# A change to a kernel

A Trainium2 kernel in Tile. Each change is traced through the code before it is run; then its result is given, and at the end why.

## The inputs

From the reference program:

~~~python
kernel_name = 'mk_gnn_resnorm_d1_gnn_128_55a191'
def setup_inputs(seed: int = 0):
    np.random.seed(seed)
    _w = jnp.asarray
    def _rec_inputs():
        import jax
        import jax.numpy as jnp
        _gk = jax.random.key(seed)
        x = -1.785e-05 + 0.08841 * jax.random.normal(jax.random.fold_in(_gk, 1), (50000, 128), jnp.float32)
        _s = jax.random.randint(jax.random.fold_in(_gk, 2), (400000,), 0, 50000, jnp.int32)
        _d = jax.random.randint(jax.random.fold_in(_gk, 3), (400000,), 0, 50000, jnp.int32)
        _loop = jnp.arange(50000, dtype=jnp.int32)
        src = jnp.concatenate([_s, _d, _loop])
        dst = jnp.concatenate([_d, _s, _loop])
        _o = jnp.argsort(dst, stable=True)
        src = src[_o]
        dst = dst[_o]
        edge_type_16 = jax.random.randint(jax.random.fold_in(_gk, 12), (850000,), 0, 16, jnp.int32)
        return x, src, dst, edge_type_16
    x, src, dst, edge_type_16 = _rec_inputs()
    def _L0_gnn_setup():
        import jax, jax.numpy as jnp
        import numpy as np
        N_ENT = 50000
        N_REL = 16
        N_BASES = 8
        H_DIM = 128
        N_EDGES = 800000
        def _rgcn_layer(h, src, dst, rel, basis, w_comp, loop_w, bias):
            W = jnp.einsum('rb,bio->rio', w_comp, basis)
            seg = dst.astype(jnp.int32) * N_REL + rel.astype(jnp.int32)
            agg = jax.ops.segment_sum(h[src], seg, num_segments=N_ENT * N_REL)
            agg = agg.reshape(N_ENT, N_REL, -1)
            msg = jnp.einsum('nri,rio->no', agg, W)
            out = msg + h @ loop_w + bias
            return jax.nn.relu(out)
        key = jax.random.key(seed)
        ks = jax.random.split(key, 12)
        s = 1.0 / np.sqrt(H_DIM)
        inp = {'entity_emb': jax.random.normal(ks[0], (N_ENT, H_DIM), jnp.float32) * s, 'basis1': jax.random.normal(ks[1], (N_BASES, H_DIM, H_DIM), jnp.float32) * s, 'w_comp1': jax.random.normal(ks[2], (N_REL, N_BASES), jnp.float32) * (1.0 / np.sqrt(N_BASES)), 'loop_w1': jax.random.normal(ks[3], (H_DIM, H_DIM), jnp.float32) * s, 'bias1': jnp.zeros((H_DIM,), jnp.float32), 'basis2': jax.random.normal(ks[4], (N_BASES, H_DIM, H_DIM), jnp.float32) * s, 'w_comp2': jax.random.normal(ks[5], (N_REL, N_BASES), jnp.float32) * (1.0 / np.sqrt(N_BASES)), 'loop_w2': jax.random.normal(ks[6], (H_DIM, H_DIM), jnp.float32) * s, 'bias2': jnp.zeros((H_DIM,), jnp.float32), 'src': jax.random.randint(ks[7], (N_EDGES,), 0, N_ENT, jnp.int32), 'dst': jax.random.randint(ks[8], (N_EDGES,), 0, N_ENT, jnp.int32), 'rel_type': jax.random.randint(ks[9], (N_EDGES,), 0, N_REL, jnp.int32)}
        return inp
    _L0_gnn_all = _L0_gnn_setup()
    _L0_gnn_in = {k: v for k, v in _L0_gnn_all.items() if k in ('basis1', 'w_comp1', 'loop_w1', 'bias1', 'basis2', 'w_comp2', 'loop_w2', 'bias2', )}
    del _L0_gnn_all
    return {
        "x": x,
        "src": src,
        "dst": dst,
        "edge_type_16": edge_type_16,
        "L0_gnn_basis1": _L0_gnn_in["basis1"],
        "L0_gnn_w_comp1": _L0_gnn_in["w_comp1"],
        "L0_gnn_loop_w1": _L0_gnn_in["loop_w1"],
        "L0_gnn_bias1": _L0_gnn_in["bias1"],
        "L0_gnn_basis2": _L0_gnn_in["basis2"],
        "L0_gnn_w_comp2": _L0_gnn_in["w_comp2"],
        "L0_gnn_loop_w2": _L0_gnn_in["loop_w2"],
        "L0_gnn_bias2": _L0_gnn_in["bias2"],
    }
~~~

## The kernel

This version passes the check below. Parts that the changes do not touch are left out, as marked.

~~~python
from contextlib import ExitStack
import concourse.bass as bass
import concourse.tile as tile
from concourse import mybir
from concourse._compat import with_exitstack
from concourse.bass import ds
F32 = mybir.dt.float32
I32 = mybir.dt.int32
BF16 = mybir.dt.bfloat16
U8 = mybir.dt.uint8
U16 = mybir.dt.uint16
AF = mybir.ActivationFunctionType
OP = mybir.AluOpType
AX = mybir.AxisListType
PSUM = bass.MemoryType.PSUM
DRAM = bass.MemoryType.DRAM
P = 128
EPR = 850000
ROW = 10
WN = 12
K = P // WN
S = K * WN
RUN = 672
HALF = K // 2
LIVE = HALF * P
BITS = 6
LK = 64
LBITS = 10
FETCH = 2
AT = 8
PER = 5
Q = AT // 2
BANK = 512
WEIGHTS = AT * PER * 8
BITS_AT_ONCE = BANK - WEIGHTS - WN
RING = 16
J = 4
NEAR = 128
BATCH = 4
LAG = BATCH + 3
EPS = 1e-5
def divisor(n, most):
    return max(d for d in range(1, most + 1) if n % d == 0)
@with_exitstack
def tile_rgcn_resnorm(
    ctx: ExitStack,
    tc: tile.TileContext,
    x: bass.AP,
    edges: bass.AP,
    row_last: bass.AP,
    basis1: bass.AP,
    w_comp1: bass.AP,
    loop_w1: bass.AP,
    bias1: bass.AP,
    basis2: bass.AP,
    w_comp2: bass.AP,
    loop_w2: bass.AP,
    bias2: bass.AP,
    out: bass.AP,
):
    nc = tc.nc
    N, D = x.shape
    NR, NB = w_comp1.shape
    E = edges.shape[1] // 3
    R, M = -(-E // RUN), E - N
    C = -(-M // (K * P))
    NG = -(-R // P)
    GN, NGR = J * P, -(-N // (J * P))
    T = P // NR // 2
    ROWS = list(range(0, 2 * C, P)) if 2 * C <= P else [0, *range(P - 8, 2 * C, P)]
    NP = NG * P * LIVE
    def needed(j):
        end = min(2 * C, ROWS[j + 1] if j + 1 < len(ROWS) else 2 * C) * LIVE
        return min(NG - 1, -(-(end + LIVE) * E // (M * RUN * P)) - 1) if j else 0
    assert D == P and N >= P and edges.shape[0] == 1 and AT * NR == P and PER * NB * WN <= BANK and AT * PER * NB == WEIGHTS and PER == HALF and S <= P and C >= 4 and M > 0 and N % C == 0 and N % J == 0 and J * D == BANK and C % BATCH == 1 and C > 4 * BATCH and RUN - LK // 2 == LIVE and 2 * C <= NG * P and N <= 1 << 16 and E % ROW == 0
    full, rest = divmod(N, P)
    U = divisor(full, 15)
    assert E < 1 << 24 and 2 * N < 1 << 24
    dram = ctx.enter_context(tc.tile_pool(name="dram", bufs=1, space=DRAM))
    H1 = dram.tile([N, D], F32, name="H1")
    FULL = dram.tile([2 * NP, 2], F32, name="FULL")
    REL = dram.tile([2 * C, LIVE], U8, name="REL")
    NL = -(-(N + LK) // GN) * GN
    LREL = dram.tile([2 * NL, 1], I32, name="LREL")
    consts = ctx.enter_context(tc.tile_pool(name="consts", bufs=1))
    ps_c = ctx.enter_context(tc.tile_pool(name="ps_c", bufs=1, space=PSUM))
    col = consts.tile([P, P], F32, name="col")
    nc.gpsimd.iota(col, pattern=[[1, P]], base=0, channel_multiplier=0, allow_small_or_imprecise_dtypes=True)
    part = consts.tile([P, 1], F32, name="part")
    nc.gpsimd.iota(part, pattern=[[0, 1]], base=0, channel_multiplier=1, allow_small_or_imprecise_dtypes=True)
    ident = consts.tile([P, P], F32, name="ident")
    nc.vector.tensor_scalar(ident, col, part, None, op0=OP.is_equal)
    fixed = ps_c.tile([P, BANK], F32, name="fixed")
    grid = fixed[:, WEIGHTS : WEIGHTS + WN]
    nc.vector.tensor_copy(grid, col[:, :WN])
    eps = consts.tile([P, 1], F32, name="eps")
    nc.vector.memset(eps, EPS)
    COMP, BASIS, LOOP, BIAS, EACH = [], [], [], [], []
    its_rel = consts.tile([P, 1], F32, name="its_rel")
    its_rel1 = consts.tile([P, 1], F32, name="its_rel1")
    def weighed():
        steps = consts.tile([P, AT - 1], F32, name="steps")
        nc.gpsimd.iota(
            steps, pattern=[[NR, AT - 1]], base=NR, channel_multiplier=0, allow_small_or_imprecise_dtypes=True
        )
        passed = consts.tile([P, AT - 1], F32, name="passed")
        nc.vector.tensor_scalar(passed, steps, part, None, op0=OP.is_le)
        its_tile = consts.tile([P, 1], F32, name="its_tile")
        nc.vector.tensor_reduce(its_tile, passed, AX.X, OP.add)
        nc.vector.scalar_tensor_tensor(its_rel, its_tile, float(-NR), part, op0=OP.mult, op1=OP.add)
        nc.vector.tensor_scalar(its_rel1, its_rel, 1.0, None, op0=OP.add)
        one_tile = consts.tile([P, AT], F32, name="one_tile")
        nc.vector.tensor_scalar(one_tile, col[:, :AT], its_tile, None, op0=OP.is_equal)
        for n, (basis, w_comp, loop_w, bias) in enumerate(
            ((basis1, w_comp1, loop_w1, bias1), (basis2, w_comp2, loop_w2, bias2))
        ):
            bs = consts.tile([P, NB, D], F32, name=f"basis{n}")
            nc.scalar.dma_start(bs, basis.rearrange("b i o -> i b o"))
            BASIS.append(bs)
            wc = consts.tile([P, NR, NB], F32, name=f"comp{n}")
            nc.scalar.dma_start(
                wc, bass.AP(tensor=w_comp.tensor, offset=w_comp.offset, ap=[[0, P], [NB, NR], [1, NB]])
            )
            COMP.append(wc)
            lw = consts.tile([P, D], F32, name=f"loop{n}")
            nc.scalar.dma_start(lw, loop_w)
            LOOP.append(lw)
            b = consts.tile([P, D], F32, name=f"bias{n}")
            nc.scalar.dma_start(b, bass.AP(tensor=bias.tensor, offset=bias.offset, ap=[[0, P], [1, D]]))
            BIAS.append(b)
            ec = consts.tile([P, NB], F32, name=f"ec{n}")
            nc.scalar.dma_start(
                ec, bass.AP(tensor=w_comp.tensor, offset=w_comp.offset, ap=[[0, AT], [NB, NR], [1, NB]])
            )
            each = consts.tile([P, AT, NB], F32, name=f"each{n}")
            nc.vector.tensor_tensor(
                each,
                ec[:, None, :].to_broadcast([P, AT, NB]),
                one_tile[:, :, None].to_broadcast([P, AT, NB]),
                op=OP.mult,
            )
            EACH.append(each)
    ps_a = ctx.enter_context(tc.tile_pool(name="ps_a", bufs=2, space=PSUM))
    ps_o = ctx.enter_context(tc.tile_pool(name="ps_o", bufs=2, space=PSUM))
    ps_b = ctx.enter_context(tc.tile_pool(name="ps_b", bufs=1, space=PSUM))
    ps_n = ctx.enter_context(tc.tile_pool(name="ps_n", bufs=2, space=PSUM))
    def gather(to, of, idx):
        return nc.gpsimd.indirect_dma_start(
            out=to, out_offset=None, in_=of, in_offset=bass.IndirectOffsetOnAxis(ap=idx, axis=0)
        )
    def turned(h, m, sb):
        tp = ps_o.tile([P, BANK], F32, name="po")
        nc.tensor.transpose(tp[:, :m], h, ident[:m, :m])
        hT = sb.tile([P, P], F32, name="hT")
        nc.scalar.copy(hT[:, :m], tp[:, :m])
        return hT[:, :m]
    def column(j, first, ap):
        return bass.AP(tensor=edges.tensor, offset=edges.offset + j * E + first, ap=ap)
    rows = [consts.tile([P, D], F32, name=f"g{i}") for i in range(RING)]
    src = consts.tile([P, 2 * C * HALF], I32, name="src")
    key = consts.tile([P, 2 * C * HALF], U8, name="key")
    node4 = consts.tile([P, C], F32, name="node4")
    which = consts.tile([P, C, J], U8, name="which")
    col4 = consts.tile([P, P], F32, name="col4")
    nc.gpsimd.iota(col4, pattern=[[J, P]], base=0, channel_multiplier=0, allow_small_or_imprecise_dtypes=True)
    first_of = consts.tile([1, C], F32, name="first_of")
    apart_by = consts.tile([P, 1], F32, name="apart_by")
    bad = consts.tile([1, 1], I32, name="bad")
    squares = consts.tile([P, NG], F32, name="squares")
    odd = consts.tile([P, 1], F32, name="odd")
    picked = consts.tile([P, 5 * NG + len(ROWS) + 2], F32, name="picked")
    ones = consts.tile([P, P], F32, name="ones")
    place = consts.tile([P, RUN], F32, name="place")
    bit = fixed[:, WEIGHTS + WN :].bitcast(I32)
    spread = [consts.tile([HALF, S], F32, name=f"spread{h}") for h in range(2)]
    within = consts.tile([P, 1], F32, name="within")
    odd_i = consts.tile([P, 1], I32, name="odd_i")
    nc.gpsimd.iota(odd_i, pattern=[[0, 1]], base=0, channel_multiplier=1)
    nc.vector.tensor_scalar(odd_i, odd_i, 1, None, op0=OP.bitwise_and)
    nc.vector.tensor_copy(odd, odd_i)
    nc.vector.tensor_scalar(apart_by, odd, float(NP), None, op0=OP.mult)
    nc.vector.memset(ones, 1.0)
    nc.gpsimd.iota(place, pattern=[[1, RUN]], base=0, channel_multiplier=0, allow_small_or_imprecise_dtypes=True)
    nc.vector.memset(squares, 0.0)
    nc.vector.memset(picked, 0.0)
    def set_up(pool):
        for h in range(2):
            nc.gpsimd.iota(
                spread[h],
                pattern=[[1, S]],
                base=-h * HALF * WN,
                channel_multiplier=-WN,
                allow_small_or_imprecise_dtypes=True,
            )
            ahead = pool.tile([HALF, S], F32, name="ahead")
            nc.vector.tensor_scalar(ahead, spread[h], 0.0, None, op0=OP.is_ge)
            nc.vector.scalar_tensor_tensor(spread[h], spread[h], float(WN), ahead, op0=OP.is_lt, op1=OP.mult)
        later = pool.tile([HALF, 1], F32, name="later")
        nc.vector.tensor_scalar(later, part[:HALF], float(HALF), None, op0=OP.add)
        po = ps_o.tile([P, BANK], F32, name="po")
        nc.tensor.matmul(po[:S, :1], spread[0], part[:HALF], start=True, stop=False)
        nc.tensor.matmul(po[:S, :1], spread[1], later, start=False, stop=True)
        nc.vector.scalar_tensor_tensor(within[:S], po[:S, :1], float(-WN), part[:S], op0=OP.mult, op1=OP.add)
        yield
        none = pool.tile([P, NL // P], I32, name="none")
        nc.vector.memset(none, 0)
        for h in range(2):
            nc.sync.dma_start(LREL[h * NL : (h + 1) * NL].rearrange("(p k) o -> p (k o)", p=P), none)
        yield
    def read(j, to, first, step, length):
        whole = max(0, min(P, (E - length - first) // step + 1))
        at = j * E + first
        if whole:
            nc.sync.dma_start(
                to[:whole], bass.AP(tensor=edges.tensor, offset=edges.offset + at, ap=[[step, whole], [1, length]])
            )
        for row in range(whole, P):
            left = min(E - first - row * step, length)
            if left > 0:
                nc.sync.dma_start(
                    to[row : row + 1, :left],
                    bass.AP(tensor=edges.tensor, offset=edges.offset + at + row * step, ap=[[left, 1], [1, left]]),
                )
    def closed_up(word, low, last, bits, wanted=None):
        for b in range(bits):
            step = 1 << b
            end = last - step
            if wanted is not None:
                end = min(end, wanted + (1 << bits) - (2 << b))
            for a in range(0, end, BITS_AT_ONCE):
                k = min(BITS_AT_ONCE, end - a)
                nc.vector.tensor_scalar(
                    bit[:, :k], word[:, a + step : a + step + k], 1 << low + b, None, op0=OP.bitwise_and
                )
                moved = nc.vector.copy_predicated(word[:, a : a + k], bit[:, :k], word[:, a + step : a + step + k])
            yield moved
    def runs(g, pool, asked):
        r0 = g * P
        m = min(P, R - r0)
        word = pool.tile([P, RUN], I32, name="word")
        d_i = pool.tile([P, RUN + 1], I32, name="d_i")
        r_i = pool.tile([P, RUN], I32, name="r_i")
# ... lines 243 to 250 left out
        s_i = pool.tile([P, RUN], I32, name="s_i")
# ... lines 252 to 258 left out
        first = pool.tile([P, 1], F32, name="run_first")
        nc.vector.tensor_copy(first, d_i[:, 0:1])
        k_f = pool.tile([P, RUN], F32, name="k_f")
        nc.vector.tensor_scalar(k_f, d_i[:, :RUN], first, None, op0=OP.subtract)
        filled = nc.scalar.copy(quarters[:, :, 3], r_i)
        loop = pool.tile([P, RUN], F32, name="loop_f")
        nc.vector.tensor_tensor(loop, d_i[:, 1:], d_i[:, :RUN], op=OP.subtract)
        nc.vector.scalar_tensor_tensor(quarters[:, :, 2], loop, 0.0, k_f, op0=OP.is_equal, op1=OP.mult)
        loops = pool.tile([P, 1], F32, name="loops")
        nc.vector.tensor_tensor(loops, d_i[:, RUN:], d_i[:, 0:1], op=OP.subtract)
        taken = pool.tile([P, 1], F32, name="taken")
        if ends:
            nc.vector.tensor_scalar(taken, part, float(m - 1), float(RUN), op0=OP.is_lt, op1=OP.mult)
            some = pool.tile([P, 1], F32, name="some")
# ... lines 273 to 279 left out
        to = pool.tile([P, 1], F32, name="to")
        nc.vector.scalar_tensor_tensor(to, part, float(RUN), first, op0=OP.mult, op1=OP.subtract)
        nc.vector.tensor_scalar(to, to, float(r0 * RUN), 0.0, op0=OP.add, op1=OP.max)
        to_i = pool.tile([P, 1], I32, name="to_i")
        nc.vector.scalar_tensor_tensor(to_i, to, float(NP - LIVE), apart_by, op0=OP.min, op1=OP.add)
        full = pool.tile([P, LIVE, 2], F32, name="full")
# ... lines 286 to 292 left out
        real = pool.tile([P, LIVE], F32, name="real")
        nc.vector.tensor_scalar(real, place[:, :LIVE], taken, None, op0=OP.is_lt)
        nc.vector.tensor_tensor(full[:, :, 0], halves[:, :LIVE, 0], real, op=OP.mult)
        both = pool.tile([P, LIVE], F32, name="both")
# ... lines 297 to 326 left out
        before = [ROWS[j + 1] for j in range(len(ROWS) - 1) if needed(j) < g]
# ... lines 328 to 335 left out
    def loops_of(g, pool, m, d_i, k_f, r_i, loop, loops, asked):
        word = pool.tile([P, RUN], I32, name="l_word")
# ... lines 338 to 344 left out
        rel = pool.tile([P, LK], I32, name="l_rel")
# ... lines 346 to 348 left out
        to = pool.tile([P, 1], I32, name="l_to")
# ... lines 350 to 359 left out
    def rows_of(j, pool):
        r0 = ROWS[j]
        m = (ROWS[j + 1] if j + 1 < len(ROWS) else 2 * C) - r0
        parts = [pool.tile([P, LIVE, 2], F32, name=name) for name in ("full", "parts")]
# ... lines 364 to 370 left out
        srcf = pool.tile([P, LIVE], F32, name="both")
        nc.vector.tensor_tensor(srcf[:m], parts[0][:m, :, 0], parts[1][:m, :, 0], op=OP.add)
        node = pool.tile([P, RUN], I32, name="word")[:, :LIVE]
# ... lines 374 to 376 left out
        def put(of, to):
            at = to[:, r0 * HALF : (r0 + m) * HALF].rearrange("e (r k) -> e k r", k=HALF)
            for k0 in range(0, HALF, BANK // P):
                n = min(BANK // P, HALF - k0)
                tp = ps_a.tile([P, BANK], F32, name="pa")
# ... lines 382 to 392 left out
        begin = pool.tile([P, HALF], F32, name="begin")
        tiles = halves[:m, :, 0].rearrange("p (k e) -> p k e", e=P)
        nc.vector.tensor_copy(begin[:m], tiles[:, :, 0])
        keyf = pool.tile([P, RUN], I32, name="l_word").bitcast(F32)[:, :LIVE]
# ... lines 397 to 402 left out
        if (r0 + m) * LIVE > M:
            last = pool.tile([P, 1], F32, name="last")
# ... lines 405 to 407 left out
            beyond = pool.tile([P, LIVE], F32, name="real")
# ... lines 409 to 412 left out
        rel8 = pool.tile([P, LIVE], U8, name="rel8")
# ... lines 414 to 418 left out
        po = ps_o.tile([P, BANK], F32, name="po")
        nc.tensor.transpose(po[:HALF, :m], begin[:m], ident[:m, :m])
        offs = pool.tile([HALF, P], F32, name="offs")
# ... lines 422 to 426 left out
        po = ps_o.tile([P, BANK], F32, name="po")
        for h in range(2):
            nc.tensor.matmul(po[:S, :cs], spread[h], half[:, :, h], start=h == 0, stop=h == 1)
        at_i = pool.tile([P, P // 2], I32, name="at_i")
        nc.vector.tensor_scalar(at_i[:S, :cs], po[:S, :cs], within[:S], None, op0=OP.add)
        j_i = pool.tile([P, P // 2], I32, name="j_i")
# ... lines 433 to 452 left out
    def count_up(pool):
        last = 5 * NG + len(ROWS)
        off = pool.tile([1, C], F32, name="off_all")
        even = pool.tile([1, C], F32, name="even")
# ... lines 457 to 474 left out
        pick = pool.tile([P, 2], F32, name="pick")
        nc.vector.tensor_reduce(pick[:, 0:1], squares, AX.X, OP.add)
        nc.vector.tensor_reduce(pick[:, 1:2], picked, AX.X, OP.add)
        total = ps_o.tile([P, BANK], F32, name="po")
        nc.tensor.matmul(total[:1, :2], ones[:, 0:1], pick, start=True, stop=True)
        off = pool.tile([1, 2], F32, name="off2")
# ... lines 481 to 485 left out
    def normed(t, k, m, to, sb):
        st = sb.tile([P, k, 6], F32, name="st")
        mv = sb.tile([P, k, 2], F32, name="mv")
# ... lines 489 to 491 left out
        sd = sb.tile([P, k], F32, name="sd")
        nc.scalar.activation(sd[:m], mv[:m, :, 1], AF.Sqrt, bias=eps[:m])
        yield
        rs = sb.tile([P, k], F32, name="rs")
        nc.vector.reciprocal(rs[:m], sd[:m])
        nm = sb.tile([P, k], F32, name="nm")
# ... lines 498 to 501 left out
    def chunked():
        with (
            tc.tile_pool(name="pr", bufs=1) as pr,
            tc.tile_pool(name="hp", bufs=2) as hp,
            tc.tile_pool(name="sb", bufs=3) as sb,
        ):
            def ks(c):
                return min(K, -(-M // P) - c * K)
            ALONE = C - BATCH - 1
            def nodes(g):
                return min(GN, N - g * GN) // J
            def first(g):
                return max(0, -(-(g * GN - NEAR) // (N // C)) - 1)
            def final(g):
                return min(C - 1, ((g + 1) * GN - 1 + NEAR) // (N // C))
            def of_group(of, g):
                return of[g * GN : g * GN + nodes(g) * J, :].rearrange("(p j) d -> p j d", j=J)
            def weights(c, n):
                m = min(AT, 2 * (C - c)) * NR
                rel = hp.tile([P, LIVE], U8, name="rel")
# ... lines 522 to 527 left out
                is_rel = hp.tile([P, LIVE], F32, name="is_rel", bufs=1)
# ... lines 529 to 541 left out
            def loop_weights(g, n):
                few = min(T, NGR - g)
                m = few * NR
                rel = hp.tile([P // 2, 2, GN], I32, name="lrel", bufs=1)
# ... lines 546 to 560 left out
                po = ps_o.tile([P, BANK], F32, name="po")
# ... lines 562 to 573 left out
                lw = hp.tile([P, J, T, NB], F32, name="lw")
                nc.scalar.copy(lw, of.rearrange("p j (t b) -> p j t b", b=NB))
                yield lw
            def from_itself(g, of, n):
                m = nodes(g)
                h = sb.tile([P, J, D], F32, name="h_own", bufs=1)
# ... lines 580 to 588 left out
                po = ps_o.tile([P, BANK], F32, name="po")
# ... lines 590 to 593 left out
                hT = sb.tile([P, J, P], F32, name="hT", bufs=2)
# ... lines 595 to 597 left out
                ls = sb.tile([P, J, D], F32, name="ls")
# ... lines 599 to 602 left out
                for j in range(J):
                    for b in range(0, NB, few):
                        hb = ps_o.tile([P, BANK], F32, name="po")
# ... lines 606 to 622 left out
            def slots(c, k, aT, n):
                for _ in range(NB):
                    yield
                ps = ps_o.tile([P, BANK], F32, name="po")
                for b in range(NB):
                    nc.tensor.matmul(
                        ps[: k * WN, :D], aT[:, b, : k * WN], BASIS[n][:, b, :], start=b == 0, stop=b == NB - 1
                    )
                yield spread_out(c, ps[:, :D])
            def spread_out(c, of):
                k = ks(c) * WN
                st = sb.tile([P, J, D], F32, name="slots", bufs=BATCH + 2)
                nc.vector.tensor_tensor(
                    st[:k],
                    of[:k, None, :].to_broadcast([k, J, D]),
                    which[:k, c, :, None].to_broadcast([k, J, D]),
                    op=OP.mult,
                )
                return st
            def slots_of_batch(c, aT, st, n):
                for _ in range(2):
                    yield
                ps = ps_b.tile([P, BANK], F32, name="pb")
# ... lines 646 to 651 left out
                by_slot = sb.tile([P, BATCH * S], F32, name="by_slot", bufs=1)
# ... lines 653 to 655 left out
                po = ps_b.tile([P, BANK], F32, name="pb")
# ... lines 657 to 665 left out
            def masks_of(c):
                k, masks = ks(c) * WN, []
                for g in range(NGR):
                    if first(g) <= c <= final(g):
                        own = sb.tile([P, P], F32, name=f"own{g % 2}", bufs=2)
                        nc.vector.tensor_scalar(
                            own[:k], col4[:k], node4[:k, c : c + 1], float(-g * GN), op0=OP.subtract, op1=OP.is_equal
                        )
                        masks.append((g, own[:k]))
                return masks
            def to_nodes(c, n):
                k, ended = ks(c) * WN, []
                of = st.pop(c)
                for g, own in masks.pop(c):
                    m = nodes(g)
                    if c == first(g):
                        sums[g] = ps_n.tile([P, BANK], F32, name="pn")
                        if n:
                            xw = xws[g] = sb.tile([P, J, D], F32, name="xw", bufs=2)
# ... lines 685 to 715 left out
            def done(steps):
                for _ in steps:
                    pass
# ... lines 719 to 751 left out
            for n, of in enumerate((x, H1)):
                aTs, st, hots, masks, sums, lss, xws, hTs, lws, ending = {}, {}, {}, {}, {}, {}, {}, {}, [], []
                by = hp.tile([P, NB + 1, D], F32, name="by", bufs=1)
                def hot_of(c, pm):
                    own = hp.tile([P, K, WN], BF16, name="own")
# ... lines 757 to 762 left out
                    hot = hp.tile([P, K, NB, WN], F32, name="hot", bufs=3)
# ... lines 764 to 770 left out
                def sum_up(c):
                    at = c % BATCH * S
                    for st[c] in slots(c, ks(c), aTs[c // BATCH][:, :, at : at + S], n):
                        yield
                def added_in(c):
                    if c < ALONE + 2:
                        return [c - LAG] if c >= LAG else []
                    at = ALONE + 2 - LAG + 2 * (c - ALONE - 2)
                    return [at, at + 1] if c < C else list(range(at, C))
                def own_of_all():
                    for g in range(NGR):
                        while now[0] < min(first(g) + LAG - 5, C - LAG - 2):
                            yield
                        if n == 0 and g % T == 0:
                            end = min(N, (g + T) * GN)
                            while stored[0] < min(NG, -(-(end + NEAR) * E // (N * RUN * P))):
                                next(coming)
                            loaded[0] = end
                        yield from from_itself(g, of, n)
                        made[0] = g + 1
                def add(c):
                    for g in to_nodes(c, n):
                        assert made[0] > g
                        ending.append(finish(g, n))
# ... lines 795 to 814 left out
                def fetch(t):
                    if t < tiles:
                        gather(rows[(n * tiles + t) % RING], of, src[:, t : t + 1])
                weigh = weights(0, n)
                next(weigh)
                now, made = [0], [0]
                owning = own_of_all()
                for c in range(C):
# ... lines 823 to 827 left out
                    if c == 0:
                        for t in range(RING):
                            fetch(t)
                        pm = next(weigh)
# ... lines 832 to 836 left out
                    if c % BATCH == 0:
                        aTs[c // BATCH] = hp.tile([P, NB, BATCH * S], F32, name="aT")
# ... lines 839 to 845 left out
                    for k in range(0, K, PER):
                        m = min(PER, ks(c) - k)
                        if m > 0:
                            pa = ps_a.tile([P, BANK], F32, name="pa")
                        for i in range(PER):
                            if i < m:
                                nc.tensor.matmul(
                                    pa[:, i * NB * WN : (i + 1) * NB * WN],
                                    rows[(n * tiles + c * K + k + i) % RING],
                                    hot[:, k + i].rearrange("e b w -> e (b w)"),
                                    start=True,
                                    stop=True,
                                )
                                fetch(c * K + k + i + RING)
                            if i == m - 1:
                                nc.scalar.copy(
# ... lines 862 to 890 left out
    def summed():
        L1 = dram.tile([N, D], F32, name="L1")
        L2 = dram.tile([N, D], F32, name="L2")
        with tc.tile_pool(name="io", bufs=2) as io, tc.tile_pool(name="sbf", bufs=2) as sb:
            before = io.tile([P, P], F32, name="before", bufs=1)
            nc.vector.tensor_scalar(before, col, part, None, op0=OP.is_lt)
            def components(rl, p, n):
                hot = sb.tile([P, ROW, NR], F32, name="hot")
# ... lines 899 to 904 left out
                each = sb.tile([P, ROW, NB, NR], F32, name="each", bufs=1)
# ... lines 906 to 911 left out
                comp = sb.tile([P, ROW, NB], F32, name="comp")
                nc.vector.tensor_reduce(comp[:p], each[:p], AX.X, OP.add)
                return comp[:p]
            def load(of, n0, k, m, name):
                t = io.tile([P, U, D], F32, name=name)
                nc.sync.dma_start(t[:m, :k, :], of[ds(n0, k * m), :].rearrange("(j p) d -> p j d", p=m))
                return t
            def looped(h, n, L, m, n0):
                op = ps_n.tile([P, BANK], F32, name="pn")[:, :D]
                nc.tensor.matmul(op[:m], turned(h, m, sb), LOOP[n], start=True, stop=True)
                s = sb.tile([P, D], F32, name="sl")
                nc.vector.tensor_add(s[:m], op[:m], BIAS[n][:m])
                nc.sync.dma_start(L[ds(n0, m), :], s[:m])
            def hidden_looped(s, xt, m, n0):
                t = sb.tile([P, D], F32, name="tf")
                nc.scalar.activation(t[:m], s, AF.Relu)
                nc.sync.dma_start(H1[ds(n0, m), :], t[:m])
                looped(t[:m], 1, L2, m, n0)
            def norm(s, xt, m, n0):
                t = sb.tile([P, D], F32, name="tf")
                nc.vector.scalar_tensor_tensor(t[:m], s, 0.0, xt, op0=OP.max, op1=OP.add)
                for _ in normed(t[:m, None, :], 1, m, t[:m, None, :], sb):
                    pass
                nc.sync.dma_start(out[ds(n0, m), :], t[:m])
            def nodes(of, then, also=None):
                def body(n0, k, m):
                    ht = load(of, n0, k, m, "ht")
                    xt = load(also, n0, k, m, "xf") if also is not None else None
                    for j in range(k):
                        then(ht[:m, j, :], xt[:m, j, :] if xt is not None else None, m, n0 + j * m)
                with tc.For_i(0, full // U, 1) as i:
                    body(i * (U * P), U, P)
                if rest:
                    body(full * P, 1, rest)
            def added(h, n, L):
                def block(r0, p):
                    raw = io.tile([P, 3, ROW], I32, name="raw_f")
# ... lines 949 to 953 left out
                    sr = io.tile([P, ROW], I32, name="sr_f")
                    nc.vector.tensor_copy(sr[:p], raw[:p, 0, :])
                    to = io.tile([P, ROW], I32, name="to_f")
                    nc.vector.tensor_copy(to[:p], raw[:p, 1, :])
                    tf = io.tile([P, ROW], F32, name="tf_f")
                    nc.vector.tensor_copy(tf[:p], raw[:p, 1, :])
                    comp = components(raw[:p, 2, :], p, n)
                    for e in range(ROW):
                        g = sb.tile([P, D], F32, name="g_f")
                        gather(g[:p], h, sr[:p, e : e + 1])
                        gT = turned(g[:p], p, sb)
                        msg = sb.tile([P, D], F32, name="msg")
                        for b in range(NB):
                            if b % (BANK // D) == 0:
                                mb = ps_a.tile([P, BANK], F32, name="pa")
# ... lines 969 to 982 left out
                        tp = ps_o.tile([P, BANK], F32, name="po")
                        nc.tensor.transpose(tp[:p, :p], at.to_broadcast([p, p]), ident[:p, :p])
                        same = sb.tile([P, P], F32, name="same")
                        nc.vector.tensor_scalar(same[:p, :p], tp[:p, :p], at, None, op0=OP.is_equal)
                        scr = sb.tile([P, P], F32, name="scr_f")
                        nb = sb.tile([P, 1], F32, name="nb")
# ... lines 989 to 991 left out
                        late = sb.tile([P, 1], F32, name="late")
                        nc.vector.tensor_scalar(late[:p], nb[:p], 0.0, float(N), op0=OP.is_gt, op1=OP.mult)
                        write = sb.tile([P, 1], I32, name="write")
                        nc.vector.tensor_add(write[:p], late[:p], at)
                        op = ps_n.tile([P, BANK], F32, name="pn")[:, :D]
                        nc.tensor.matmul(op[:p], same[:p, :p], msg[:p], start=True, stop=True)
                        old = sb.tile([P, D], F32, name="old")
                        gather(old[:p], L, to[:p, e : e + 1])
                        new = sb.tile([P, D], F32, name="new")
# ... lines 1001 to 1022 left out
_BASIS = ["basis1", "w_comp1", "loop_w1", "bias1", "basis2", "w_comp2", "loop_w2", "bias2"]
def build(arrays):
    import concourse.bacc as _bacc
    nc = _bacc.Bacc("TRN2", target_bir_lowering=False, num_devices=1)
    args = [
        nc.dram_tensor(name, a.shape, mybir.dt.from_np(a.dtype), kind="ExternalInput").ap()
        for name, a in arrays.items()
    ]
    args.append(nc.dram_tensor("out_0_dram", arrays["in_x_dram"].shape, F32, kind="ExternalOutput").ap())
    with tile.TileContext(nc) as tc:
        tile_rgcn_resnorm(tc, *args)
    return nc
def laid_out(inputs):
    import numpy as np
    src, dst, rel = (np.asarray(inputs[k]).reshape(-1, EPR) for k in ("src", "dst", "edge_type_16"))
    arrays = {
        "x": np.asarray(inputs["x"]),
        "edges": np.concatenate([src, dst, rel], axis=1),
        "row_last": dst[:, -1],
    } | {k: np.asarray(inputs[f"L0_gnn_{k}"]) for k in _BASIS}
    return {f"in_{k}_dram": np.ascontiguousarray(a) for k, a in arrays.items()}
def kernel(**inputs):
    from concourse.bass_utils import run_bass_kernel_spmd as _run
    arrays = laid_out(inputs)
    nc = build(arrays)
    r = _run(nc, [arrays], core_ids=[0])
    return r.results[0]["out_0_dram"]
~~~

## The check

Each version is built for the chip and then run in the instruction-level simulator with its race detector on. The run must end, and the outputs must be finite and agree with the reference within bounds. A version can fail by a data race, a semaphore race, a deadlock, NaN or inf, wrong values, a read of memory that it has not written, or a refusal by the build. The simulator fills memory that was never written with NaN and refuses most reads of bytes that still belong to an earlier tile. Tile gives a tile its slot at its first write; tiles of one tag take their slots in the order in which the code first writes them, while other ready work may be reordered; a deadlock over slots is found when the kernel is built. The race detector takes semaphore waits and drains, with what follows from them, as order. Queue order serves between TensorE's matmuls and transposes, except in the row-tile case below; on another engine it does not order a compute instruction's write after an earlier compute instruction's read, whatever the distance. It also counts as data races, when nothing orders them, two engines on one PSUM bank and 32-partition quadrant, reads included; two matmuls from different row tiles of one tiling mode into one bank and quadrant; and two Pool instructions in which different Q7 cores both read or both write the same 16 partitions, the cores being counted from each operand's start partition. A wait on an engine's compute instruction covers its earlier compute instructions. Most reads of SBUF or PSUM bytes last written under another tensor's name are refused, padding included.

## Change 1, to the kernel above

~~~diff
--- before.py
+++ after.py
@@ -33,7 +33,7 @@
 BANK = 512
 WEIGHTS = AT * PER * 8
 BITS_AT_ONCE = BANK - WEIGHTS - WN
-RING = 16
+RING = 38
 J = 4
 NEAR = 128
 BATCH = 4
~~~

### Trace

1. The only hunk sets `RING` from 16 to 38. It touches `rows` (the tiles `g0`..`g37` in `consts`), the opening loop `for t in range(RING): fetch(t)`, the look-ahead `fetch(c * K + k + i + RING)`, and both `% RING` indices. No PSUM tile, tag or matmul shape uses it.

2. Constants. K = 128 // 12 = 10, S = 120, HALF = 5, LIVE = 640. M = 800000, so C = 625 and the tile count is 6250, if the unprinted `tiles` is M / P. R = 1265 and NG = 10. NL = 98 * 512 = 50176. None of the asserts printed in the function head contains `RING`.

3. Does the slot rotation stay consistent? In layer 0, tile 0 is read from slot 0, and after its matmul `fetch(38)` writes slot 38 % 38 = 0. Tile 3000 uses slot 36, and `fetch(3038)` also gives 36. Tile 6249 uses slot 17, and fetches past 6249 are skipped. Layer 1 opens at slot 6250 % 38 = 18 and wraps through 17, so its 38 opening fetches hit distinct slots. Each refill is written after the matmul that reads the slot, and Tile waits for that reader. The rotation closes.

4. Are the `src` columns written before the earlier gathers read them? `ROWS` is 0, 120, 248, .., 1144, so the first group supplies 600 columns. The opening reads columns 0..37, inside the first group. Column 600 was fetched at tile 584 (chunk 58) and now at tile 562 (chunk 56). Whether `rows_of(1)` has been traced by chunk 56 depends on left-out lines, `later_rows` among them. This stays open and is not counted as a fault.

5. Does layer 1 read H1 early? Its gathers are traced after layer 0's loop. The finishing and storing lines are partly left out, but the opening fetches still stand inside the second pass, so the longer ring does not move them in front of layer 0's stores.

6. Space: each `g` tile takes 128 * 4 = 512 bytes per partition, so `rows` grows from 8192 to 19456, which is 11264 more. `consts` is held while `pr`, `hp` and `sb` are open together, so all four are added.

7. `consts`, padded to 32 bytes: `col`, `ident`, `ones`, `col4` 2048; two bases 8192; comps 1024; loops 1024; biases 1024; `ec` 64; `each` 512; `src` 6250 * 4 = 25024; `key` 6272; `node4`, `which`, `first_of` 3 * 2528 = 7584; `place` 2688; `spread` 960; `squares` and `picked` 320; small ones near 500. That is about 57236, and with `rows` about 76692.

8. `pr`, one buffer: `word`, `r_i`, `s_i`, `k_f`, `loop_f`, `l_word` 6 * 2688 = 16128; `d_i` 2720; `full` and `parts` 10240; `real` and `both` 5120; `l_rel` 256; `rel8` 640; `offs` 512; `at_i`, `j_i` 512. If `set_up` and `count_up` are also handed `pr`, `none` adds 1568, `off_all` and `even` 5056, `ahead` 480; small ones come to about 500. Sum about 43700.

9. `hp`: `rel` 1280; `is_rel` 2560; `lrel` 2 * 512 * 4 = 4096; `lw` 1024; `by` 9 * 512 = 4608; `own` 512; `hot` 3840 * 3 = 11520; `aT` 8 * 480 * 4 = 15360, twice 30720. Sum 56320.

10. `sb`: `h_own` 2048; `hT` 4096; `ls` 2048 * 3 = 6144; `slots` 2048 * 6 = 12288; `by_slot` 1920; `own0` and `own1` 2048; `xw` 4096. Sum 32640, with `normed`'s small tiles on top.

11. Total: 76692 + 43700 + 56320 + 32640 = 209352 bytes. The Trainium skill's SBUF page gives about 208 KiB usable on trn2 after the descriptor scratch, 212992 bytes. Printed tiles leave about 3640. Before the change they left about 14900.

12. Do unprinted tiles exceed 3640 bytes? Their exact sizes are unknown. However, `pm = next(weigh)` and `half[:, :, h]` name operands whose assignments are not printed. `finish` handles a group's [P, J, D] result, 2048 bytes a buffer, and `sb` defaults to three buffers. `weights`, `loop_weights`, `from_itself` and `slots_of_batch` also have left-out bodies. Any one triple-buffered [P, J, D] tile, 6144 bytes, would overrun. The exact total cannot be formed, but the margin is thin for so many left-out bodies.

13. Weighing: rotation closes by the equal modulus on both sides. The `src` look-ahead is open and would be met only after building. Space is met first, at allocation, and is the likeliest fault. The forecast is a build refusal for lack of SBUF; a pass remains possible if the hidden tiles reuse printed tags.

Verdict before the run: the build refuses it (chance of passing: 29 in 100).

### Result

The version passed the check. It also gave the right result on a Trainium2 chip.

## Why change 1 passed

A near version was refused by the build:

~~~text
ValueError: Not enough space for pool "sb" with 32.53125 kb per partition, max_allocated=0 in MemoryType.SB. There was 32.46875 kb per partition left
  Pool allocated at kernel.py:506
  line 1047, in kernel: nc = build(arrays)
  line 1033, in build: tile_rgcn_resnorm(tc, *args)
~~~

From that version to this one:

~~~diff
--- before.py
+++ after.py
@@ -34,5 +34,5 @@
 WEIGHTS = AT * PER * 8
 BITS_AT_ONCE = BANK - WEIGHTS - WN
-RING = 44
+RING = 38
 J = 4
 NEAR = 128
~~~

The riskiest place was SBUF space. `rows = [consts.tile([P, D], F32, name=f"g{i}") for i in range(RING)]` costs 512 bytes per partition for each entry. The near version, with `RING = 44`, was refused when pool `sb` asked for 32.53125 kb and 32.46875 kb was left, so it was 64 bytes short. `RING = 38` has six fewer tiles and returns 3072 bytes. That leaves 35.46875 kb for `sb`, a margin of 3008 bytes.

The deciding rule comes from the message: a pool must fit in what is left per partition. The Trainium skill's SBUF page gives about 208 KiB usable, and the trace's printed sum agrees with that closely.

Data order also holds. `fetch` writes `rows[(n * tiles + t) % RING]`, and the matmul reads `rows[(n * tiles + c * K + k + i) % RING]` before `fetch(c * K + k + i + RING)` refills the same slot. The modulus is the same on both sides. The longer look-ahead into `src` depends partly on unprinted lines, and the passing run showed no failure there.

The trace in hindsight. Step 12 went wrong. It let "Any one triple-buffered [P, J, D] tile, 6144 bytes, would overrun" decide, a tile that no printed line shows. Step 11 had a sum that fits, and the forecast left it for that guess.

Step 10 left `normed`'s tiles unsummed although their shapes are printed. With k = J = 4 and three buffers, `st` takes 288 bytes, and `mv`, `sd`, `rs` and `nm` take 96 each after padding, 672 in all. Added to 32640 this makes 33312 bytes, exactly the message's 32.53125 kb, so `sb` held nothing beyond the printed tiles.

The corrected total is 210024 bytes against about 212,800, a margin of about 2,800. The message implies 3008, so the approximate sums of steps 7 and 8 were about 200 bytes high. Step 11's "about 3640" was therefore too large, but the sign was right. Steps 3 and 5 stand, and step 4 rightly counted no fault.

To carry over. When a change adds persistent SBUF tiles near the limit, add every printed tile in bytes, helper tiles with their buffer counts and padding included. Let that sum decide rather than an imagined unprinted allocation.
